# A change to a kernel

A Trainium2 kernel in Tile for eight cores. Each change is traced through the code before it is run; then its result is given, and at the end why.

## The inputs

From the reference program:

~~~python
kernel_name = 'mk_xattn_ffn_d2_seqx_r4_30d0ad'
~~~

The reference program's inputs, by name, type and shape, before any split over the cores:

~~~text
x: bfloat16 [4, 1024, 256]
ctx_768: bfloat16 [4, 77, 192]
L0_xattn_Wq: bfloat16 [256, 1024]
L0_xattn_Wk: bfloat16 [192, 1024]
L0_xattn_Wv: bfloat16 [192, 1024]
L0_xattn_Wo: bfloat16 [1024, 256]
L0_xattn_bo: bfloat16 [256]
L0_ffn_gate_w: bfloat16 [8, 256]
L0_ffn_W1: bfloat16 [8, 384, 256]
L0_ffn_W2: bfloat16 [8, 256, 192]
L0_ffn_Ws1: bfloat16 [768, 256]
L0_ffn_Ws2: bfloat16 [256, 384]
L1_xattn_Wq: bfloat16 [256, 256]
L1_xattn_bq: bfloat16 [256]
L1_xattn_Wk: bfloat16 [192, 256]
L1_xattn_bk: bfloat16 [256]
L1_xattn_Wv: bfloat16 [192, 256]
L1_xattn_bv: bfloat16 [256]
L1_xattn_Wo: bfloat16 [256, 256]
L1_xattn_bo: bfloat16 [256]
L1_xattn_ln_gamma: bfloat16 [256]
L1_xattn_ln_beta: bfloat16 [256]
L1_ffn_weight: bfloat16 [256, 256]
L1_ffn_bias: bfloat16 [256]
~~~

## The kernel

This version passes the check below. Parts that the changes do not touch are left out, as marked.

~~~python
import numpy as np
import ml_dtypes
from concourse import mybir
F32 = mybir.dt.float32
BF = mybir.dt.bfloat16
ACTF = mybir.ActivationFunctionType
ALU = mybir.AluOpType
AX = mybir.AxisListType
NK = 77
CW = 8 * NK
HB = 4 * NK
PADW = 128 + 2 * NK + 128
EPS = 1e-5
TBL_LN_EXP = 6
TBL_SILU = 18
TBL_COST = 1300.0
def input_shard_spec():
    b = ("core_a", "core_b")
    return {"x": (b, "hbm", None), "ctx_768": (b, None, None)}
class Thread:
    def __init__(self, gen, prio, t):
        self.gen, self.prio, self.t, self.req = gen, prio, t, None
        self.pend = t
class Planner:
    def __init__(self, slots):
        self.free = {"PE": 0.0, "ACT": 0.0, "DVE": 0.0, "POOL": 0.0, "SP": 0.0}
        self.slots = dict(slots)
        self.events = {}
        self.threads = []
        self.cur = None
        self.table = TBL_LN_EXP
        self.on_table = None
    def add(self, gen, prio, t=0.0):
        self.threads.append(Thread(gen, prio, t))
    def fire(self, name):
        self.events[name] = max(self.cur.t, self.cur.pend)
    def rel(self, tag):
        self.slots[tag] += 1
    def step(self, th):
        self.cur = th
        try:
            th.req = next(th.gen)
        except StopIteration:
            self.threads.remove(th)
    def start_of(self, th):
        r = th.req
        if r[0] == "op":
            t = max(th.t, self.free[r[1]])
            if r[1] == "ACT" and r[4] and r[4] != self.table:
                t += TBL_COST
            return t
        if r[0] == "acq":
            return th.t if self.slots[r[1]] > 0 else None
        if r[0] == "ev":
            return max(th.t, self.events[r[1]]) if r[1] in self.events else None
        if r[0] == "join":
            return max(th.t, th.pend)
        raise ValueError(r)
    def run(self):
        for th in list(self.threads):
            self.step(th)
        now = 0.0
        while self.threads:
            best = None
            for th in self.threads:
                s = self.start_of(th)
                if s is not None and (best is None or (s, th.prio) < best[0]):
                    best = ((s, th.prio), th)
            assert best is not None, [(t.prio, t.req) for t in self.threads]
            (s, _), th = best
            r = th.req
            now = max(now, s)
            if r[0] == "op":
                if r[1] == "ACT" and r[4] and r[4] != self.table:
                    self.table = r[4]
                    self.on_table(r[4])
                self.free[r[1]] = s + r[2]
                if r[5]:
                    th.pend = max(th.pend, s + r[2] + r[3])
                else:
                    th.t = s + r[2] + r[3]
            elif r[0] == "acq":
                self.slots[r[1]] -= 1
                th.t = max(s, now)
            else:
                th.t = s
            self.step(th)
def pe(cols, n=1, a=False):
    return ("op", "PE", n * max(25.0, cols * 0.46), 330.0, None, a)
def act(n, psum=True, tbl=None, a=False):
    return ("op", "ACT", (n + (61 if psum else 112)) / 1.2, 200.0, tbl, a)
def dve(n, mode=1, ptr=0, a=False):
    return ("op", "DVE", n / 0.96 / mode + 68 + 59 * ptr, 140.0, None, a)
def pool(n, a=False):
    return ("op", "POOL", 90 + n * 1.7, 120.0, None, a)
def acq(tag):
    return ("acq", tag)
def ev(name):
    return ("ev", name)
JOIN = ("join",)
def kernel(tc, ins, outs):
    nc = tc.nc
    V, S, G, T = nc.vector, nc.scalar, nc.gpsimd, nc.tensor
    out = outs[0]
# ... lines 105 to 122 left out
    wscr = nc.dram_tensor("w_scr", [2, 8, 256], BF)
    last_act = [None]
    tbl_ins = [None]
    def nosync(later, earlier, why):
        tc.add_manual_dep(
            later.ins,
            earlier.ins.name,
            mybir.DependencyInfo(mybir.DependencyClass.NoSync, mybir.DependencyReason.DATA),
            reason=why,
        )
    since_table = []
    def load_table(set_id):
        i = S.add_instruction(
            mybir.InstLoadActFuncSet(
                name=nc.get_next_instruction_name(),
                engine=mybir.EngineType.Activation,
                ins=[],
                outs=[],
                act_func_set_id=set_id,
            )
        )
        for e in since_table:
            nosync(i, e, "table order")
        since_table.clear()
        tbl_ins[0] = i
    def tab(i):
        nosync(i, tbl_ins[0], "table order")
        since_table.append(i)
        return i
    PL = Planner({"sc": 2, "tp": 2, "o": 2})
    PL.on_table = load_table
    load_table(TBL_LN_EXP)
    with (
        tc.sbuf_pool(name="w", bufs=1) as P,
        tc.sbuf_pool(name="wk", bufs=2) as W,
        tc.psum_pool(name="ps", bufs=1) as PS,
    ):
        _n = [0]
        def sb(shape, dt, name):
            return P.tile(shape, dt, name=name)
        def wk(shape, dt, tag, bufs=2):
            _n[0] += 1
            return W.tile(shape, dt, name=f"{tag}_{_n[0]}", tag=tag, bufs=bufs)
        def psum(tag, bufs, shape, dt):
            _n[0] += 1
            return PS.tile(shape, dt, name=f"{tag}_{_n[0]}", tag=tag, bufs=bufs)
        def sc_t():
            return psum("sc", 2, [128, 2, 512], F32)
        def tp_t(shape, dt):
            return psum("tp", 2, shape, dt)
        def o_t(shape):
            return psum("o", 2, shape, F32)
        kbd = sb([128, 8, 2 * NK], BF, "kbd")
        G.memset(kbd[:], 0.0)
# ... lines 177 to 181 left out
        G.memset(vbd1[:], 0.0)
        def load(eng, shape, dt, name, src, dst=None):
            t = sb(shape, dt, name)
            eng.dma_start(out=t[:], in_=src)
            return t
        def rows(nm, p):
            return ins[nm][:].rearrange("(k p) n -> p k n", p=p)
        SP, GP, AC = nc.sync, nc.gpsimd, nc.scalar
        x = load(SP, [128, 4, 256], BF, "x", ins["x"][0].rearrange("(p i) d -> p i d", i=4))
# ... lines 191 to 197 left out
        sel = load(GP, [8, CW], BF, "sel", sel_d[:])
        nc.gpsimd.dma_start(out=vo[104:105, 1, 4, :], in_=ins["L0_xattn_bo"][:].unsqueeze(0))
        gw = load(GP, [8, 256], BF, "gw", ins["L0_ffn_gate_w"][:])
        cf = load(GP, [128, 136], F32, "cf", cf_d[:])
        identf, hmask = cf[:, 0:128], cf[:, 128:136]
        ws1T = sb([128, 2, 768], BF, "ws1T")
        SP.dma_start_transpose(out=ws1T[:], in_=ins["L0_ffn_Ws1"][:])
        ws2T = sb([128, 3, 256], BF, "ws2T")
        SP.dma_start_transpose(out=ws2T[:], in_=ins["L0_ffn_Ws2"][:])
        w1T = sb([128, 2, 2, 1536], BF, "w1T")
        def load_w1(e):
            for yg in range(2):
                SP.dma_start_transpose(
                    out=w1T[:, :, yg, e * 192 : (e + 1) * 192],
                    in_=ins["L0_ffn_W1"][e, yg * 192 : (yg + 1) * 192, :],
                )
        for e in range(3):
            load_w1(e)
        w2 = sb([128, 2, 8, 192], BF, "w2")
# ... lines 217 to 233 left out
        brow = {}
        def load_row(nm):
            brow[nm] = load(SP, [128, 256], BF, "b_" + nm, ins[nm][:].partition_broadcast(128))
        load_row("L1_xattn_bk")
        hone = load(SP, [128, 5, 8], BF, "hone", hone_d[:])
        wq1 = load(SP, [128, 2, 256], BF, "wq1", rows("L1_xattn_Wq", 128))
        bqc = load(SP, [128, 2], BF, "bqc", ins["L1_xattn_bq"][:].rearrange("(k p) -> p k", p=128))
        wo1 = load(SP, [128, 2, 256], BF, "wo1", rows("L1_xattn_Wo", 128))
        for nm in ("L1_xattn_bq", "L1_xattn_bo", "L1_xattn_ln_gamma", "L1_xattn_ln_beta", "L1_ffn_bias"):
            load_row(nm)
        eps_t = sb([128, 1], F32, "eps_t")
        V.memset(eps_t[:], EPS)
        ones_f = sb([1, 128], F32, "ones_f")
        V.memset(ones_f[:], 1.0)
        NEN = 3
# ... lines 249 to 273 left out
        def rstd(src, bias=True, cost=1):
            l = wk([128, 1], F32, "lnv", 6)
            r = wk([128, 1], F32, "rstd", 8)
            yield act(1, False, TBL_LN_EXP)
            if bias:
                tab(S.activation(l[:], src, ACTF.Ln, bias=eps_t[:]))
            else:
                tab(S.activation(l[:], src, ACTF.Ln))
            yield act(1, False, TBL_LN_EXP)
            tab(S.activation(r[:], l[:], ACTF.Exp, scale=-0.5))
            return r
        def ln_stats(src):
            st = wk([128, 6], F32, "st", 6)
            mv = wk([128, 2], F32, "mv", 8)
            yield dve(256)
            V.bn_stats(st[:], src)
            yield dve(8)
            V.bn_aggr(mv[:], st[:])
            r = yield from rstd(mv[:, 1:2])
            return mv, r
        def ln_to_T(src, dstT, i, eng="ACT"):
            mv, r = yield from ln_stats(src)
            xn = wk([128, 256], BF, "xn", 4)
            yield dve(256, 2, 2)
            V.tensor_scalar(xn[:], src, mv[:, 0:1], r[:], ALU.subtract, ALU.mult)
            yield from transpose_pair(xn, dstT, i, eng)
        def transpose_pair(xn, dstT, i, eng="ACT"):
            yield acq("tp")
            yield pe(128, 2)
            tp = tp_t([128, 2, 128], BF)
            for k in range(2):
                T.transpose(tp[:, k], xn[:, k * 128 : (k + 1) * 128], ident[:])
            d = dstT[:, :, i * 128 : (i + 1) * 128]
            if eng == "ACT":
                yield act(256)
                S.copy(d, tp[:])
            else:
                yield dve(256)
                V.tensor_copy(d, tp[:])
            PL.rel("tp")
        def pre_ctx():
            yield ("op", "SP", 0.0, 2300.0, None, False)
            yield acq("tp")
            yield pe(128, 2)
            tp = tp_t([96, 2, NK + 1], BF)
            for k in range(2):
                T.transpose(tp[:, k, :NK], ctx[:, k * 96 : (k + 1) * 96], ident[:NK, :NK])
            yield dve(154)
            V.tensor_copy(ctxT[:], tp[:, :, :NK])
            PL.rel("tp")
            PL.fire("ctxT")
        def pre_kv(w_, is_v, t0):
            yield ("op", "SP", 0.0, t0, None, False)
            yield ev("ctxT")
            yield acq("sc")
            yield pe(NK, 16)
            kp = sc_t()
# ... lines 331 to 334 left out
            for hh in range(2):
                src = kp[hh * 64 : hh * 64 + 64, 0:2, 0:HB].rearrange("p b (a c) -> p b a c", c=NK)
                if is_v:
                    d = vbd[hh * 64 : hh * 64 + 64, :, 128 + hh * NK : 128 + (hh + 1) * NK]
                else:
                    d = kbd[hh * 64 : hh * 64 + 64, :, hh * NK : (hh + 1) * NK]
                d = d.rearrange("p (b a) c -> p b a c", b=2)
                sc_ = 1.0 if is_v else 0.125
                if hh:
                    yield act(CW, a=True)
                    S.mul(d, src, sc_)
                else:
                    yield dve(CW, a=True)
                    V.tensor_scalar(d, src, sc_, None, ALU.mult)
            yield JOIN
            PL.rel("sc")
            PL.fire("vbd" if is_v else "kbd")
        def pre_m(c, f):
            yield ("op", "SP", 0.0, 6000.0, None, False)
            yield ev("kbd")
            yield acq("sc")
            yield pe(154, 4)
            mp = sc_t()
# ... lines 358 to 367 left out
            if f:
                yield act(CW)
                S.copy(d, mp[:, :, 0:HB])
            else:
                yield dve(CW)
                V.tensor_copy(d, mp[:, :, 0:HB])
            PL.rel("sc")
            PL.fire(f"m{c}{f}")
        def pre_vo(c, j0, nj):
            yield ev("vbd")
            yield acq("sc")
            gl = []
            for j in range(j0, j0 + nj):
                r0 = j * 128
                rn = min(128, CW - r0)
                gl.append((j, r0, rn, [g for g in range(4) if g * 154 < r0 + rn and (g + 1) * 154 > r0]))
            yield pe(256, sum(len(g[3]) for g in gl))
            vp = sc_t()
# ... lines 386 to 395 left out
            if nj == 4:
                yield act(1024)
                S.copy(vo[:, c, j0 : j0 + 4].rearrange("p (b a) n -> p b a n", b=2), vp[:].rearrange("p b (a n) -> p b a n", a=2))
            else:
                yield dve(256)
                V.tensor_copy(vo[:104, c, 4], vp[:104, 0, 0:256])
            PL.rel("sc")
            PL.fire(f"vo{c}{j0}")
        def pre_x(i):
            yield ("op", "SP", 0.0, 2300.0, None, False)
            yield from ln_to_T(x[:, i], xnT, i)
            PL.fire(f"xn{i}")
        def pre_gate():
            yield ("op", "SP", 0.0, 15000.0, None, False)
            yield acq("tp")
            yield pe(64, 2)
            tp = tp_t([128, 2, 8], BF)
            for k in range(2):
                T.transpose(tp[:, k], gw[:, k * 128 : (k + 1) * 128], ident[:8, :8])
            yield dve(16)
            V.tensor_copy(gwT[:], tp[:])
            PL.rel("tp")
            PL.fire("gwT")
        def max_and_exp(bt, dst, scale=None):
            nm = wk([128, 8], BF, "nm", 4)
            yield dve(CW)
            V.tensor_reduce(
                nm[:].rearrange("p (b h) -> p b h", b=2),
                bt[:, :, 0:HB].rearrange("p b (h k) -> p b h k", k=NK),
                AX.X,
                ALU.max,
                negate=True,
            )
            yield acq("tp")
            yield pe(128)
            mt = tp_t([8, 128], BF)
            T.transpose(mt[:], nm[:], ident[:])
            mT = wk([8, 128], BF, "mT", 4)
            yield act(128)
            S.copy(mT[:], mt[:])
            PL.rel("tp")
            yield pe(HB, 2)
            for b_ in range(2):
                T.matmul(
                    bt[:, b_, 0:HB],
                    mT[:],
                    sel[:, b_ * HB : (b_ + 1) * HB],
                    start=False,
                    stop=True,
                    skip_group_check=True,
                )
            yield act(CW, True, TBL_LN_EXP)
            d = dst.rearrange("p (b n) -> p b n", b=2)
            if scale is None:
                tab(S.activation(d, bt[:, :, 0:HB], ACTF.Exp))
            else:
                tab(S.activation(d, bt[:, :, 0:HB], ACTF.Exp, scale=scale))
            PL.rel("sc")
        def to_eT(en):
            yield acq("tp")
            yield pe(128, 5)
            tp = tp_t([128, 5, 128], BF)
            for j in range(5):
                T.transpose(tp[:, j], en[:, j * 128 : (j + 1) * 128], ident[:])
            eT = wk([128, 5, 128], BF, "eT", 3)
            yield act(640)
            S.copy(eT[:], tp[:])
            PL.rel("tp")
            return eT
        NP = 4
        def attn0_chunk(i, c, o):
            yield ev(f"xn{i}")
            yield ev(f"m{c}0")
            yield ev(f"m{c}1")
            yield acq("sc")
            yield pe(HB, 4)
            bt = sc_t()
            for b_ in range(2):
                for k in range(2):
                    T.matmul(
                        bt[:, b_, 0:HB],
                        xnT[:, k, i * 128 : (i + 1) * 128],
                        m0[:, k, c, b_ * HB : (b_ + 1) * HB],
                        start=k == 0,
                        stop=k == 1,
                    )
            e = wk([128, CW], BF, "e", 3)
            yield from max_and_exp(bt, e[:])
            e3 = e[:].rearrange("p (h k) -> p h k", k=NK)
            sm = wk([128, 8], F32, "sm", 4)
            yield dve(CW)
            V.tensor_reduce(sm[:], e3, AX.X, ALU.add)
            rs = wk([128, 8], F32, "rs", 4)
            yield dve(90)
            V.reciprocal(rs[:], sm[:])
            en = en_buf[(i % NEN) * 2 + c]
            n3 = en[:, 0:CW].rearrange("p (h k) -> p h k", k=NK)
            rb = rs[:].unsqueeze(2).broadcast_to([128, 8, NK])
            yield pool(NP * NK, a=True)
            G.tensor_tensor(n3[:, 8 - NP :], e3[:, 8 - NP :], rb[:, 8 - NP :], ALU.mult)
            yield dve((8 - NP) * NK, a=True)
            V.tensor_tensor(n3[:, 0 : 8 - NP], e3[:, 0 : 8 - NP], rb[:, 0 : 8 - NP], ALU.mult)
            yield JOIN
            eT = yield from to_eT(en)
            yield ev(f"vo{c}0")
            yield ev(f"vo{c}4")
            if c == 0:
                yield acq("o")
                o[0] = o_t([128, 256])
            else:
                yield ev(f"o0_{i}")
            yield pe(256, 5)
            for j in range(5):
                T.matmul(o[0][:], eT[:, j], vo[:, c, j], start=c == 0 and j == 0, stop=c == 1 and j == 4)
            PL.fire(f"o{c}_{i}")
        def attn0_tail(i, o):
            yield ev(f"o1_{i}")
            yield dve(256)
            V.tensor_tensor(x1[:, i], o[0][:], x[:, i], ALU.add)
            PL.rel("o")
            yield from ln_to_T(x1[:, i], xn1T, i)
            PL.fire(f"xn1_{i}")
        def router(h):
            yield ev("gwT")
            for i in (2 * h, 2 * h + 1):
# ... lines 521 to 530 left out
            V.tensor_copy(lg[:], lp[:])
            PL.rel("tp")
            top = wk([128, 2, 8], F32, "top")
            for q_ in range(2):
                yield dve(8)
                V.max(top[:, q_], lg[:, q_])
            ls = wk([128, 2, 8], F32, "ls")
            yield dve(16)
# ... lines 539 to 541 left out
            tab(S.activation(le[:], ls[:], ACTF.Exp))
            rs = wk([128, 2], F32, "rrs")
            yield dve(16)
            V.tensor_reduce(rs[:], le[:], AX.X, ALU.add)
            yield dve(90)
            V.reciprocal(rs[:], rs[:])
            kp = wk([128, 2, 8], F32, "kp")
            yield dve(16)
# ... lines 550 to 553 left out
            yield dve(16)
            V.tensor_tensor(wd[:], kp[:], rs[:].unsqueeze(2).broadcast_to([128, 2, 8]), ALU.mult)
            yield acq("tp")
            yield pe(128, 2)
# ... lines 558 to 561 left out
            S.copy(wTh[h][:], tp[:].rearrange("p a b -> p (a b)"))
            PL.rel("tp")
            yield ("op", "SP", 600.0, 2000.0, None, False)
            nc.sync.dma_start(out=wscr[h], in_=wTh[h][:])
            yield ("op", "SP", 2000.0, 2500.0, None, False)
            for lo, t0, par in ((0, 0, 0), (0, 1, 0), (64, 0, 0), (64, 1, 1), (0, 2, 1), (64, 2, 1)):
                if t0 != 1:
# ... lines 569 to 572 left out
                    )
                else:
                    nc.sync.dma_start(
                        out=wb[h][lo : lo + 64, 1::3, :],
# ... lines 577 to 580 left out
        def ffn_w1(t, k, yg):
            if t < 3:
                c0 = yg * 384 + t * 128
                return ws1T[:, k, c0 : c0 + 128]
            u = t - 3
            return w1T[:, k, yg, u * 128 : (u + 1) * 128]
        def ffn_group(h, gi, acc):
            g = groups[gi]
            n = len(g)
            for i in (2 * h, 2 * h + 1):
                yield ev(f"xn1_{i}")
            yield ("op", "SP", 0.0, 0.0, None, False)
            yield acq("sc")
            yield pe(256, 4 * n)
            hp = sc_t()
            for q_, t in enumerate(g):
                for yg in (1, 0):
                    for k in range(2):
                        T.matmul(
                            hp[:, yg, q_ * 256 : (q_ + 1) * 256],
                            ffn_w1(t, k, yg),
                            xn1T[:, k, h * 256 : (h + 1) * 256],
                            start=k == 0,
                            stop=k == 1,
                        )
            sg = wk([128, 512], BF, "sg", 3)
            yield act(256 * n, True, TBL_SILU)
            tab(S.activation(sg[:, 0 : 256 * n], hp[:, 1, 0 : 256 * n], ACTF.Silu))
            a2 = wk([128, 512], BF, "a2", 3)
            yield dve(256 * n)
            V.tensor_tensor(a2[:, 0 : 256 * n], hp[:, 0, 0 : 256 * n], sg[:, 0 : 256 * n], ALU.mult)
            PL.rel("sc")
            ex = [q_ for q_, t in enumerate(g) if t >= 3]
            if ex:
                yield ev(f"wb{h}")
                c0, c1 = ex[0] * 256, (ex[-1] + 1) * 256
                t0 = g[ex[0]] - 3
                yield dve(c1 - c0, 2)
                V.tensor_tensor(
                    a2[:, c0:c1],
                    a2[:, c0:c1],
                    wb[h][:, t0 : t0 + len(ex), :].rearrange("p a b -> p (a b)"),
                    ALU.mult,
                )
            if gi == 0:
                yield acq("o")
                acc[0] = o_t([128, 2, 256])
                V.memset(acc[0][:], 0.0)
            else:
                yield ev(f"acc{h}_{gi-1}")
            yield pe(256, 2 * n)
            for q_, t in enumerate(g):
                w2s = ws2T[:, t] if t < 3 else w2T[:, t - 3]
                for i in range(2):
                    T.matmul(
                        acc[0][:, i],
                        a2[:, q_ * 256 + i * 128 : q_ * 256 + (i + 1) * 128],
                        w2s,
                        start=False,
                        stop=t == 14,
                        skip_group_check=True,
                    )
            PL.fire(f"acc{h}_{gi}")
        def ffn_tail(h, acc):
            yield ev(f"acc{h}_7")
            for q_ in range(2):
                i = 2 * h + q_
                yield dve(256)
                V.tensor_tensor(x2[:, i], acc[0][:, q_], x1[:, i], ALU.add)
                PL.fire(f"x2_{i}")
            PL.rel("o")
        def pre1():
            yield ("op", "SP", 0.0, 22000.0, None, False)
            yield ev("ctxT")
            yield acq("sc")
            yield pe(256, 2)
            kp1 = sc_t()
# ... lines 658 to 679 left out
            )
            PL.rel("sc")
            hm_b = hmask.unsqueeze(2).broadcast_to([128, 8, NK])
            for f in range(2):
# ... lines 684 to 694 left out
            yield dve(1)
            V.tensor_scalar(kss[:], kss[:], 1e-24, None, ALU.max)
            kl = wk([NK, 1], F32, "kl", 1)
            yield act(1, False, TBL_LN_EXP)
# ... lines 699 to 741 left out
        def scale_chain(src, tag):
            t_ = wk([128, 1], F32, tag + "t", 1)
            V.tensor_reduce(t_[:], src, AX.X, ALU.max)
            V.tensor_scalar(t_[:], t_[:], 1e-12, None, ALU.max)
            V.reciprocal(t_[:], t_[:])
            s_ = wk([128, 1], F32, tag + "s", 1)
            V.tensor_scalar(s_[:], t_[:], 448.0, 448.0, ALU.mult, ALU.min)
            i_ = wk([128, 1], F32, tag + "i", 1)
            V.reciprocal(i_[:], s_[:])
            return s_, i_
        def quant(dst, src, asrc, s_, shape, tag):
            t_ = wk(shape, F32, tag + "t", 2)
            V.tensor_scalar(t_[:], asrc, s_[:], 1.5 * 2.0**14, ALU.mult, ALU.max)
            w_ = wk(shape, F32, tag + "w", 2)
            V.scalar_tensor_tensor(w_[:], src, s_[:], t_[:], ALU.mult, ALU.add)
            V.tensor_tensor(w_[:], w_[:], t_[:], ALU.subtract)
            V.tensor_scalar(dst, w_[:], 448.0, -448.0, ALU.min, ALU.max)
        wq_state = {}
        def pre_w():
            yield ("op", "SP", 0.0, 24000.0, None, False)
            wabs = wk([128, 1], F32, "wabs", 1)
            yield dve(512)
            V.tensor_reduce(wabs[:], wf[:], AX.XY, ALU.max, apply_absolute_value=True)
            yield acq("tp")
            yield pe(512)
            tp = tp_t([1, 128], F32)
            T.transpose(tp[:], wabs[:], identf)
            row = wk([1, 1], F32, "wrow", 1)
            yield dve(128)
            V.tensor_reduce(row[:], tp[:], AX.X, ALU.max)
            PL.rel("tp")
            yield acq("tp")
            yield pe(25)
            bc = tp_t([128, 1], F32)
            T.matmul(bc[:], ones_f[:], row[:], start=True, stop=True)
            yield dve(1, a=True)
            s_, i_ = scale_chain(bc[:], "ws")
            PL.rel("tp")
            wq_state["i"] = i_
            awf = wk([128, 2, 256], F32, "awf", 1)
            yield act(512, False)
            S.activation(awf[:], wf[:], ACTF.Abs, scale=2.0**20)
            wqz = wk([128, 2, 256], BF, "wqz", 1)
            yield dve(2000)
            quant(wqz[:], wf[:], awf[:], s_, [128, 2, 256], "qw")
            yield acq("tp")
            yield pe(128, 4)
            tp = tp_t([128, 2, 2, 128], BF)
            for o_ in range(2):
                for k in range(2):
                    T.transpose(tp[:, k, o_], wqz[:, o_, k * 128 : (k + 1) * 128], ident[:])
            yield act(512)
            S.copy(wfT[:].rearrange("p k (o c) -> p k o c", o=2), tp[:])
            PL.rel("tp")
            PL.fire("wfT")
        st1 = [dict() for _ in range(4)]
        def l1_head(i):
            yield ev(f"x2_{i}")
            st = st1[i]
            st["x2b"] = x2b = wk([128, 256], F32, "x2b", 4)
            yield pool(256, a=True)
            G.tensor_tensor(x2b[:], x2[:, i], brow["L1_xattn_ln_beta"][:], ALU.add)
            yield from ln_to_T(x2[:, i], xn2T, i)
            PL.fire(f"xn2_{i}")
            yield acq("tp")
            yield pe(128, 4)
            qp = tp_t([128, 2, 128], F32)
            for f in range(2):
                for k in range(2):
                    T.matmul(
                        qp[:, f],
                        wq1[:, k, f * 128 : (f + 1) * 128],
                        xn2T[:, k, i * 128 : (i + 1) * 128],
                        start=k == 0,
                        stop=k == 1,
                    )
            yield act(256)
            for f in range(2):
                S.activation(qT[:, f, i * 128 : (i + 1) * 128], qp[:, f], ACTF.Identity, bias=bqf[:, f : f + 1])
            PL.rel("tp")
            PL.fire(f"qT_{i}")
        def l1_q(i):
            yield ev(f"xn2_{i}")
            st = st1[i]
            yield acq("o")
            yield pe(256, 2)
            qp = o_t([128, 256])
            for k in range(2):
                T.matmul(qp[:], xn2T[:, k, i * 128 : (i + 1) * 128], wq1[:, k], start=k == 0, stop=k == 1)
            q = wk([128, 256], F32, "q", 2)
            yield dve(256)
            V.tensor_tensor(q[:], qp[:], brow["L1_xattn_bq"][:], ALU.add)
            PL.rel("o")
            qsq = wk([128, 256], F32, "qsq")
            qss = wk([128, 1], F32, "qss", 4)
            yield act(256, False)
            S.activation(qsq[:], q[:], ACTF.Square, accum_out=qss[:])
            yield dve(1)
            V.tensor_scalar(qss[:], qss[:], 1e-24, 16.0, ALU.max, ALU.mult)
            st["qr"] = yield from rstd(qss[:], bias=False)
            PL.fire(f"qr_{i}")
            st["qbo"] = qbo = wk([128, 256], F32, "qbo", 3)
            yield pool(256)
            G.tensor_tensor(qbo[:], q[:], brow["L1_xattn_bo"][:], ALU.add)
            PL.fire(f"qbo_{i}")
        def l1_chunk(i, f, o):
            yield ev("pre1")
            yield ev(f"qT_{i}")
            yield acq("sc")
            yield pe(HB, 2)
            bt = sc_t()
            kf = kbd1[:, f].rearrange("p h k -> p (h k)")
            for b_ in range(2):
                T.matmul(
                    bt[:, b_, 0:HB],
                    qT[:, f, i * 128 : (i + 1) * 128],
                    kf[:, b_ * HB : (b_ + 1) * HB],
                    start=True,
                    stop=True,
                )
            yield ev(f"qr_{i}")
            en = en_buf[(i % NEN) * 2 + f]
            yield from max_and_exp(bt, en[:, 0:CW], st1[i]["qr"][:])
            eT = yield from to_eT(en)
            if f == 0:
                yield acq("o")
                o[0] = o_t([128, 16, 17])
            else:
                yield ev(f"p0_{i}")
            yield pe(51, 5)
            for j in range(5):
                h0 = j * 128 // NK
                h1 = min(j * 128 + 127, CW - 1) // NK + 1
                T.matmul(
                    o[0][:, f * 8 + h0 : f * 8 + h1, :],
                    eT[:, j],
                    vb1[:, f, j, h0:h1, :],
                    start=f == 0 and j == 0,
                    stop=f == 1 and j == 4,
                    skip_group_check=True,
                )
            PL.fire(f"p{f}_{i}")
        def l1_tail(i, o):
            yield ev(f"p1_{i}")
            st = st1[i]
            rs = wk([128, 16], F32, "rs1", 2)
            yield dve(90)
            V.reciprocal(rs[:], o[0][:, :, 16])
            on = wk([128, 16, 16], BF, "on", 2)
            yield dve(256)
            V.tensor_tensor(on[:], o[0][:, :, 0:16], rs[:].unsqueeze(2).broadcast_to([128, 16, 16]), ALU.mult)
            PL.rel("o")
            yield acq("tp")
            yield pe(128, 2)
            tp = tp_t([128, 2, 128], BF)
            onf = on[:].rearrange("p h d -> p (h d)")
            for k in range(2):
                T.transpose(tp[:, k], onf[:, k * 128 : (k + 1) * 128], ident[:])
            oT = wk([128, 2, 128], BF, "oT", 2)
            yield act(256)
            S.copy(oT[:], tp[:])
            PL.rel("tp")
            yield acq("o")
            yield pe(256, 2)
            o2 = o_t([128, 256])
            for k in range(2):
                T.matmul(o2[:], oT[:, k], wo1[:, k], start=k == 0, stop=k == 1)
            yield ev(f"qbo_{i}")
            y = wk([128, 256], F32, "y")
            yield dve(256)
            V.tensor_tensor(y[:], o2[:], st["qbo"][:], ALU.add)
            PL.rel("o")
            mv, r = yield from ln_stats(y[:])
            yield dve(256, 2, 2)
            V.tensor_scalar(y[:], y[:], mv[:, 0:1], r[:], ALU.subtract, ALU.mult)
            eng, ee = (G, pool) if i < 3 else (V, dve)
            yield ee(256)
            eng.tensor_tensor(y[:], y[:], brow["L1_xattn_ln_gamma"][:], ALU.mult)
            yield ee(256)
            eng.tensor_tensor(x3[:, i], y[:], st["x2b"][:], ALU.add)
            mv, r = yield from ln_stats(x3[:, i])
            yield dve(256, 2, 2)
            V.tensor_scalar(z[:, i], x3[:, i], mv[:, 0:1], r[:], ALU.subtract, ALU.mult)
            yield dve(256)
            V.tensor_reduce(am[:, i : i + 1], z[:, i], AX.X, ALU.max, apply_absolute_value=True)
            PL.fire(f"am_{i}")
            if i < 3:
                yield from z_T(i)
        def z_T(i):
            yield acq("tp")
# ... lines 932 to 940 left out
            yield JOIN
            PL.rel("tp")
            G_ = brow["L1_ffn_bias"]
            yield pool(256)
# ... lines 945 to 954 left out
        PL.add(pre_kv(wv, True, 5500.0), 20)
        for c in range(2):
            PL.add(pre_vo(c, 0, 4), 21 + c)
            PL.add(pre_vo(c, 4, 1), 21 + c)
        PL.add(pre_gate(), 300)
        os_ = [[None] for _ in range(4)]
        for i in range(4):
            for c in range(2):
                PL.add(attn0_chunk(i, c, os_[i]), 100 + 10 * i + c)
            PL.add(attn0_tail(i, os_[i]), 100 + 10 * i + 5)
        accs = [[None], [None]]
        for h in range(2):
            PL.add(router(h), 101 + 20 * h)
            for gi in range(8):
                PL.add(ffn_group(h, gi, accs[h]), 500 + 100 * h + gi)
            PL.add(ffn_tail(h, accs[h]), 500 + 100 * h)
        PL.add(pre1(), 460)
        PL.add(pre_w(), 470)
        o1_ = [[None] for _ in range(4)]
        for i in range(4):
            b = 800 + 20 * i
            PL.add(l1_head(i), b)
            PL.add(l1_q(i), b + 1)
            for f in range(2):
                PL.add(l1_chunk(i, f, o1_[i]), b + 2 + f)
            PL.add(l1_tail(i, o1_[i]), b + 5)
        PL.run()
        am1 = wk([128, 1], F32, "am1", 1)
        V.tensor_reduce(am1[:], am[:], AX.X, ALU.max)
        tp = tp_t([1, 128], F32)
        T.transpose(tp[:], am1[:], identf)
        mine = sb([1, 1], F32, "mine")
        V.tensor_reduce(mine[:], tp[:], AX.X, ALU.max)
        every = sb([1, 8, 1], F32, "every")
        V.tensor_copy(every[:, :, 0], am[0:1, 2:3].broadcast_to([1, 8]))
        with tc.collective(replica_groups=[list(range(8))], shared_outs=[every[:]], sems=1) as cc:
            (recv,) = cc.sems
            inc = cc.remote_dma_broadcast_einops(every[:], mine[:], remote_sem=recv, repeat="R p f -> S p R f")
            cc.wait_inc(recv, inc, acquire=[every[:]])
        def drive(gen):
            for _ in gen:
                pass
        PL.cur = Thread(None, 0, 0)
        drive(z_T(3))
        bc = tp_t([128, 8], F32)
# ... lines 1000 to 1004 left out
        res = sb([128, 4, 256], BF, "res")
        for h in range(2):
            sl = slice(h * 256, (h + 1) * 256)
            quant(zq[:, :, sl], zT[:, :, sl], az[:, :, sl], s_, [128, 2, 256], "qw")
            for i in (2 * h, 2 * h + 1):
                fo = o_t([128, 256])
                for k in range(2):
                    T.matmul(fo[:], zq[:, k, i * 128 : (i + 1) * 128], wfT[:, k], start=k == 0, stop=k == 1)
                V.scalar_tensor_tensor(res[:, i], fo[:], comb[:], x3[:, i], ALU.mult, ALU.add)
        gath = sb([128, 8, 1024], BF, "gath")
        V.tensor_copy(gath[0:1, :, 0:1], every[:])
        with tc.collective(replica_groups=[list(range(8))], shared_outs=[gath[:]], sems=1) as cc:
            (recv,) = cc.sems
            inc = cc.remote_dma_broadcast_einops(
                gath[:], res[:].rearrange("p i d -> p (i d)"), remote_sem=recv, repeat="R p f -> S p R f"
            )
            cc.wait_inc(recv, inc, acquire=[gath[:]])
        for r in range(8):
            nc.sync.dma_start(
                out=out[r // 2, (r % 2) * 512 : (r % 2 + 1) * 512, :].rearrange("(p i) d -> p (i d)", i=4),
                in_=gath[:, r],
            )
~~~

## The check

Each version is built for the chip and then run in the instruction-level simulator with its race detector on. The run must end, and the outputs must be finite and agree with the reference within bounds. A version can fail by a data race, a semaphore race, a deadlock, NaN or inf, wrong values, a read of memory that it has not written, or a refusal by the build. The simulator fills memory that was never written with NaN and refuses most reads of bytes that still belong to an earlier tile. Tile gives a tile its slot at its first write; tiles of one tag take their slots in the order in which the code first writes them, while other ready work may be reordered; a deadlock over slots is found when the kernel is built.

## Change 1, to the kernel above

~~~diff
--- before.py
+++ after.py
@@ -14,6 +14,8 @@
 TBL_LN_EXP = 6
 TBL_SILU = 18
 TBL_COST = 1300.0
+TBL_WAIT = 600.0
+WINDOW = 80.0
 def input_shard_spec():
     b = ("core_a", "core_b")
     return {"x": (b, "hbm", None), "ctx_768": (b, None, None)}
@@ -47,7 +49,7 @@
         if r[0] == "op":
             t = max(th.t, self.free[r[1]])
             if r[1] == "ACT" and r[4] and r[4] != self.table:
-                t += TBL_COST
+                t = max(t, th.t + TBL_WAIT) + TBL_COST
             return t
         if r[0] == "acq":
             return th.t if self.slots[r[1]] > 0 else None
@@ -61,13 +63,18 @@
             self.step(th)
         now = 0.0
         while self.threads:
-            best = None
+            best, cand = None, []
             for th in self.threads:
                 s = self.start_of(th)
-                if s is not None and (best is None or (s, th.prio) < best[0]):
-                    best = ((s, th.prio), th)
-            assert best is not None, [(t.prio, t.req) for t in self.threads]
-            (s, _), th = best
+                if s is not None:
+                    cand.append((s, th.prio, th))
+            assert cand, [(t.prio, t.req) for t in self.threads]
+            best = min(cand, key=lambda c: c[:2])
+            eng = best[2].req[1] if best[2].req[0] == "op" else None
+            if eng:
+                near = [c for c in cand if c[2].req[0] == "op" and c[2].req[1] == eng and c[0] <= best[0] + WINDOW]
+                best = min(near, key=lambda c: (c[1], c[0]))
+            s, _, th = best
             r = th.req
             now = max(now, s)
             if r[0] == "op":
@@ -86,13 +93,13 @@
                 th.t = s
             self.step(th)
 def pe(cols, n=1, a=False):
-    return ("op", "PE", n * max(25.0, cols * 0.46), 330.0, None, a)
+    return ("op", "PE", n * max(25.0, cols * 0.53), 200.0, None, a)
 def act(n, psum=True, tbl=None, a=False):
-    return ("op", "ACT", (n + (61 if psum else 112)) / 1.2, 200.0, tbl, a)
+    return ("op", "ACT", (n + (61 if psum else 112)) / 1.2, 170.0, tbl, a)
 def dve(n, mode=1, ptr=0, a=False):
     return ("op", "DVE", n / 0.96 / mode + 68 + 59 * ptr, 140.0, None, a)
 def pool(n, a=False):
-    return ("op", "POOL", 90 + n * 1.7, 120.0, None, a)
+    return ("op", "POOL", 90 + n * 1.85, 150.0, None, a)
 def acq(tag):
     return ("acq", tag)
 def ev(name):
@@ -481,6 +488,7 @@
                     )
             e = wk([128, CW], BF, "e", 3)
             yield from max_and_exp(bt, e[:])
+            PL.cur.prio += 100
             e3 = e[:].rearrange("p (h k) -> p h k", k=NK)
             sm = wk([128, 8], F32, "sm", 4)
             yield dve(CW)
@@ -862,6 +870,7 @@
             yield ev(f"qr_{i}")
             en = en_buf[(i % NEN) * 2 + f]
             yield from max_and_exp(bt, en[:, 0:CW], st1[i]["qr"][:])
+            PL.cur.prio += 60
             eT = yield from to_eT(en)
             if f == 0:
                 yield acq("o")
@@ -961,10 +970,10 @@
         for i in range(4):
             for c in range(2):
                 PL.add(attn0_chunk(i, c, os_[i]), 100 + 10 * i + c)
-            PL.add(attn0_tail(i, os_[i]), 100 + 10 * i + 5)
+            PL.add(attn0_tail(i, os_[i]), 50 + i)
         accs = [[None], [None]]
         for h in range(2):
-            PL.add(router(h), 101 + 20 * h)
+            PL.add(router(h), 60 + h)
             for gi in range(8):
                 PL.add(ffn_group(h, gi, accs[h]), 500 + 100 * h + gi)
             PL.add(ffn_tail(h, accs[h]), 500 + 100 * h)
@@ -972,13 +981,14 @@
         PL.add(pre_w(), 470)
         o1_ = [[None] for _ in range(4)]
         for i in range(4):
-            b = 800 + 20 * i
-            PL.add(l1_head(i), b)
-            PL.add(l1_q(i), b + 1)
+            PL.add(l1_head(i), 720 + i)
+            PL.add(l1_q(i), 730 + i)
             for f in range(2):
-                PL.add(l1_chunk(i, f, o1_[i]), b + 2 + f)
-            PL.add(l1_tail(i, o1_[i]), b + 5)
-        PL.run()
+                PL.add(l1_chunk(i, f, o1_[i]), 800 + 10 * i + f)
+            PL.add(l1_tail(i, o1_[i]), 700 + i)
+        engs = mybir.EngineType
+        with tc.manual_schedule(engines={engs.PE, engs.Activation, engs.DVE, engs.Pool}):
+            PL.run()
         am1 = wk([128, 1], F32, "am1", 1)
         V.tensor_reduce(am1[:], am[:], AX.X, ALU.max)
         tp = tp_t([1, 128], F32)
~~~

### Trace

**Step 1. Hunks in order.**
- `TBL_WAIT`, `WINDOW`: two planner constants, no buffer.
- `start_of`: an ACT request that needs another table starts at `max(t, th.t + TBL_WAIT) + TBL_COST`.
- `run`: among requests for one engine within 80 ns of the earliest, the lowest priority number wins.
- `pe`, `act`, `pool`: new cost figures.
- `PL.cur.prio += 100` in `attn0_chunk` and `+= 60` in `l1_chunk`, after the exponent. Tags and buffers involved include `e`, `eT`, `en_buf`, `o`.
- Priorities: `attn0_tail` 50+i, `router` 60+h, `l1_head` 720+i, `l1_q` 730+i, `l1_chunk` 800+10i+f, `l1_tail` 700+i.
- `PL.run()` inside `tc.manual_schedule` for PE, ACT, DVE and Pool. No shape, index, operand or `bufs` value changes.

**Step 2. Planner mechanics.** Is `near` ever empty, or is `PL.cur` wrong at the new lines? `best` itself satisfies `c[0] <= best[0] + WINDOW`, so `near` holds at least one entry. `min(cand, key=lambda c: c[:2])` compares only numbers. `step` sets `self.cur = th` before `next`, and `yield from max_and_exp` resumes in the same thread, so `PL.cur.prio += 100` changes its own chunk. These lines close the question.

**Step 3. Data order in the new trace.** Can a consumer be emitted before its producer? Each `ev(name)` blocks until `fire`, and `fire` stands after the emitting lines, for example `PL.fire(f"xn{i}")` after `ln_to_T`. Tile builds dependencies from the trace and inserts the semaphores, so VectorE read-after-write and PSUM bank exclusion stay covered. No explicit semaphore is touched.

**Step 4. PSUM tags.** `sc` is acquired before `sc_t()` and released after the last access, as in `PL.rel("sc")` after the exponent. With two slots, bt2 takes the slot of bt0 only after exp0 has been emitted. `tp` and `o` follow the same pattern. In `pre_w`, `PL.rel("tp")` follows `scale_chain(bc[:], "ws")`. A fixed order therefore never puts a third live tile before the release of the first.

**Step 5. Can the planner itself run out of candidates?** An `l1_chunk` holds `sc` while it waits for `qr_i`, and `l1_q` needs `o`, one slot of which `acc1` may hold until its groups obtain `sc`. For an `acq` the start is `th.t`. The eight groups of h=1 wait from `xn1_3`, earlier than any `qT_i`, so they obtain `sc` before any L1 chunk. The circular wait does not form, and the assert stays quiet.

**Step 6. SBUF rings without `acq`.** The planner does not model these. In a fixed engine order a ring write that waits for a reader emitted later is fatal only if that reader sits behind something that needs the write. Candidates are `a2` (3), `e` (3), `eT` (3), `qbo` (3) and `y` (2).

**Step 7. `a2`.** The write `V.tensor_tensor(a2[...], hp..., sg...)` precedes `yield ev(f"wb{h}")`, and `sc` has already been released. If groups 1, 2 and 3 wait for `wb0` and group 4 writes `a2`, DVE blocks on the slot of group 1, whose multiply by `wb` comes later on DVE. Is this reached? The SP requests put `wb0` about 7.1 µs after the router's arithmetic, so near 10 µs after `xn1_1`. Attention heads asked for `sc` earlier and take it first. The remaining attention tails, the router and `pre_w` (priority 470, `dve(2000)` about 2.15 µs) all beat 500 on DVE. Silu also pays 1900 ns when the table differs. Four to five `a2` writes before `wb0` look unlikely, though `groups` and part of `router` are left out. For h=1, eight groups of h=0 come first, so `wb1` has time.

**Step 8. `e` and the raised tails.** Heads have priorities 100 to 131, and sums 200 to 231. One head is roughly: bt matmul 850, maximum 850, transpose 340, copy 330, correction 530, exponent 730, about 3.6 µs per slot, two slots. Each head uses 710 ns of DVE, and each tail about 710+162+390. exp5 needs the `e` slot of chunk 2, freed by the multiply of chunk 2. With chunks 0 and 1 exponentiated near 2.7 µs, exp5 comes near 9.8 µs. DVE time in between, less four maxima, is about 4.3 µs, against 3.8 µs for three tails plus part of `attn0_tail(0)`.

If exp5 precedes the multiply of chunk 2, a loop needs a further link, such as the `xn` of tail 0 on DVE before that multiply and its `rstd` on ACT after exp5. The margin is narrow. ACT also carries eT copies of 584 ns and `vo` copies, which delay the heads and widen it. Latency between stages lets tails into DVE gaps. This stays the main possible fault, not a shown one.

**Step 9. `eT` and `vo`.** Could the fourth `eT` copy sit on ACT before the `vo` copy that the first matmul needs? `pre_vo` asks for `sc` at the time of `vbd`, while chunks ask after the two `m` events of their own `c`. `vo` copies are thus emitted about when the first heads run, well before a fourth `eT`. Parts of `pre_kv` and `pre_vo` are left out.

**Step 10. `qbo` and `y`.** `l1_q(3)` may put `qbo` of row 3 on Pool before the `y` add of row 0 on DVE. Pool then waits, but that add needs `qbo` of row 0 and PE, ACT and DVE work, nothing on Pool after it. It is a stall, not a cycle. For `y`, row 2 would have to write before row 0 is normalised, about 1.2 µs after its add. That looks unlikely, but priority 700 for row 0 and the two `o` slots do not close it.

**Step 11. `en_buf`.** Index `(i % NEN) * 2 + c` makes row 3 rewrite row 0's buffer. Row 0's transposes must be emitted first. After the exponent an L1 chunk needs only `tp` and PE, and `acq` serves the oldest request, so row 0 is not passed by three rows. In attention, row 0's tail (200) precedes row 3's tail (230). The padding columns are not rewritten.

**Step 12. Tables.** `load_table` runs at the moment the planner changes table, before the step that emits the activation, and `nosync(i, tbl_ins[0], ...)` points backwards in the trace. A fixed ACT order agrees with these edges. The Trainium skill's ScalarE page says that a function missing from the active set gives a wrong result without a fault. Here each tabled activation follows its load.

**Step 13. Weighing.** Shapes, indices and operands do not change, so wrong numbers, races and uninitialised reads could come from the diff only through the changed order of emission, looked at in Steps 3 and 11. The one serious risk is a build-time slot cycle under fixed order, first at `e` (Step 8), then at `a2` (Step 7). Neither is shown by the estimates. The riskiest access is the exponent into a reused `e` slot, kept in step by the two-slot `yield acq("sc")`. The forecast is a pass, with deadlock the clear alternative.

Verdict before the run: it passes the check (chance of passing: 57 in 100).

### Result

The version deadlocked.

~~~text
concourse.bass_interp.DeadlockException: Deadlock detected!
Tile a2_192_905 (needed by I-921, InstTensorTensor from kernel.py::619) is waiting for a slot of tag 'a2' of pool 'wk' (bufs=3); all of that tag's slots are held by a2_166_805, a2_175_836, a2_191_903.
Tile sc_195_922 (needed by I-923, InstMatmult from kernel.py::607) is waiting for a slot of tag 'sc' of pool 'ps' (bufs=2); all of that tag's slots are held by sc_181_861, sc_193_907.
If the tiles on a line above must be live at the same time, raise bufs= for their tag or give some of them another tag.
Core 0, ins I-924, InstMatmult from kernel.py::607 deadlocked waiting for instruction I-923, InstMatmult from kernel.py::607 to start in instruction I-924
Core 0, ins I-925, InstMatmult from kernel.py::607 deadlocked waiting for instruction I-924, InstMatmult from kernel.py::607 to start in instruction I-925
Core 0, ins I-929, InstMatmult from kernel.py::607 deadlocked waiting for instruction I-928, InstMatmult from kernels/tile_own_1
~~~

## Trying a fix

Step 7 found it: under the fixed DVE order from `tc.manual_schedule`, I-921's first write of a2_192_905 precedes whatever would free a2_166_805, a2_175_836 or a2_191_903. Matmul I-923 lacks an `sc` slot behind it. The message is cut. `a2` needs planner slots, released after its matmuls.

~~~diff
--- before.py
+++ after.py
@@ -157,5 +157,5 @@
         since_table.append(i)
         return i
-    PL = Planner({"sc": 2, "tp": 2, "o": 2})
+    PL = Planner({"sc": 2, "tp": 2, "o": 2, "a2": 3, "e": 3, "eT": 3, "y": 2})
     PL.on_table = load_table
     load_table(TBL_LN_EXP)
@@ -460,4 +460,5 @@
             PL.rel("sc")
         def to_eT(en):
+            yield acq("eT")
             yield acq("tp")
             yield pe(128, 5)
@@ -487,4 +488,5 @@
                         stop=k == 1,
                     )
+            yield acq("e")
             e = wk([128, CW], BF, "e", 3)
             yield from max_and_exp(bt, e[:])
@@ -505,4 +507,5 @@
             V.tensor_tensor(n3[:, 0 : 8 - NP], e3[:, 0 : 8 - NP], rb[:, 0 : 8 - NP], ALU.mult)
             yield JOIN
+            PL.rel("e")
             eT = yield from to_eT(en)
             yield ev(f"vo{c}0")
@@ -516,4 +519,5 @@
             for j in range(5):
                 T.matmul(o[0][:], eT[:, j], vo[:, c, j], start=c == 0 and j == 0, stop=c == 1 and j == 4)
+            PL.rel("eT")
             PL.fire(f"o{c}_{i}")
         def attn0_tail(i, o):
@@ -615,4 +619,5 @@
             yield act(256 * n, True, TBL_SILU)
             tab(S.activation(sg[:, 0 : 256 * n], hp[:, 1, 0 : 256 * n], ACTF.Silu))
+            yield acq("a2")
             a2 = wk([128, 512], BF, "a2", 3)
             yield dve(256 * n)
@@ -649,4 +654,5 @@
                         skip_group_check=True,
                     )
+            PL.rel("a2")
             PL.fire(f"acc{h}_{gi}")
         def ffn_tail(h, acc):
@@ -849,5 +855,5 @@
             st["qr"] = yield from rstd(qss[:], bias=False)
             PL.fire(f"qr_{i}")
-            st["qbo"] = qbo = wk([128, 256], F32, "qbo", 3)
+            st["qbo"] = qbo = wk([128, 256], F32, "qbo", 4)
             yield pool(256)
             G.tensor_tensor(qbo[:], q[:], brow["L1_xattn_bo"][:], ALU.add)
@@ -890,4 +896,5 @@
                     skip_group_check=True,
                 )
+            PL.rel("eT")
             PL.fire(f"p{f}_{i}")
         def l1_tail(i, o):
@@ -917,4 +924,5 @@
                 T.matmul(o2[:], oT[:, k], wo1[:, k], start=k == 0, stop=k == 1)
             yield ev(f"qbo_{i}")
+            yield acq("y")
             y = wk([128, 256], F32, "y")
             yield dve(256)
@@ -929,4 +937,5 @@
             yield ee(256)
             eng.tensor_tensor(x3[:, i], y[:], st["x2b"][:], ALU.add)
+            PL.rel("y")
             mv, r = yield from ln_stats(x3[:, i])
             yield dve(256, 2, 2)
~~~

Each write of `a2`, `e`, `eT` or `y` is now emitted only after the last access to a freed slot, so its wait points backwards in every engine order. `qbo` has a slot per row for 1 KiB more per partition. The new risk is the planner's assert: groups hold `sc` while waiting for `a2`. The router needs no `sc`, and older requests are served first, so a pass is likelier; rings such as `xn` or `mv` remain ungated. Chance of passing: 66 in 100.

The patched version was refused by the build.

~~~text
ValueError: Not enough space for pool "wk" with 49.8125 kb per partition, max_allocated=0 in MemoryType.SB. There was 49.59375 kb per partition left
Pool allocated at kernel.py:164
~~~

### A second try, on top of the first

The run shows nothing yet about the `a2` fault: the first patch fell short on space, so the build refused it before any slot order could be tried. Pool `wk` asked for 49.8125 kb per partition with 49.59375 kb left, 0.21875 kb too much. The only line of the patch that adds bytes is the fourth `qbo` buffer: a [128, 256] F32 tile takes 256 * 4 = 1024 bytes per partition, so three buffers bring the pool to 48.8125 kb. The planner slots for `a2`, `e`, `eT` and `y` take no memory. The repair returns `qbo` to three buffers and gives it the same treatment without space: a slot is acquired before the Pool add that writes it and released after the `y` add, its last reader.

~~~diff
--- before.py
+++ after.py
@@ -157,5 +157,5 @@
         since_table.append(i)
         return i
-    PL = Planner({"sc": 2, "tp": 2, "o": 2, "a2": 3, "e": 3, "eT": 3, "y": 2})
+    PL = Planner({"sc": 2, "tp": 2, "o": 2, "a2": 3, "e": 3, "eT": 3, "y": 2, "qbo": 3})
     PL.on_table = load_table
     load_table(TBL_LN_EXP)
@@ -855,5 +855,6 @@
             st["qr"] = yield from rstd(qss[:], bias=False)
             PL.fire(f"qr_{i}")
-            st["qbo"] = qbo = wk([128, 256], F32, "qbo", 4)
+            yield acq("qbo")
+            st["qbo"] = qbo = wk([128, 256], F32, "qbo", 3)
             yield pool(256)
             G.tensor_tensor(qbo[:], q[:], brow["L1_xattn_bo"][:], ALU.add)
@@ -928,4 +929,5 @@
             yield dve(256)
             V.tensor_tensor(y[:], o2[:], st["qbo"][:], ALU.add)
+            PL.rel("qbo")
             PL.rel("o")
             mv, r = yield from ln_stats(y[:])
~~~

The pool now needs 48.8125 kb of 49.59375 kb, so the refusal goes. `l1_q` waits for `qbo` after firing `qr_i` and releasing `o`, so it blocks no chunk, and row 3 can only wait for an earlier row's `y` add. What stays untested is the order of the gates: the planner's assert if groups hold both `sc` slots while `a2` waits, or a slot cycle at an ungated ring such as `xn`. A pass remains the likelier outcome. Chance of passing: 70 in 100.

The patched version passed the check.

The pass confirms that counting slots in the planner, within the space left, removes the deadlock; no chip ran it. It cures the fault with three `a2` buffers. A group may now hold `sc` while waiting for `a2`. The second try's "it blocks no chunk" is too strong: `l1_tail` waits for `qbo_{i}` while it holds an `o` slot, which a chunk with `f == 0` also needs. The `e`, `eT`, `y` and `qbo` gates are not proven singly, and `q` stays uncounted. "The router needs no `sc`" guessed at left-out lines.

## Why change 1 failed

In a fixed engine order, a tile write that waits for a slot blocks everything behind it on its engine, so nothing that frees the slot may stand behind that write, directly or through other waits. This follows from `tc.manual_schedule` and the deadlock message. Here DVE waits at I-921, a write of a fourth `a2` tile, and PE waits at I-923, an FFN matmul without an `sc` slot. The readers of `a2` include the second FFN matmuls on PE, and an FFN group frees `sc` only by its `a2` write on DVE, so the two waits can hold each other. The message does not print which readers stand behind I-921 and I-923, so that link is inferred. Before the change Tile was free to reorder other ready work, and the same three `a2` buffers passed.

On a chip. The build stops while the instructions are being ordered, so no program exists and nothing reaches a chip.

The trace in hindsight. Step 7 quoted the right write, then closed with "Four to five `a2` writes before `wb0` look unlikely", resting on estimated times and on heads taking `sc` first, neither traced. It followed only the `wb` wait. The matmuls also wait on `ev(f"acc{h}_{gi-1}")`, so one late group keeps later groups' `a2` held, while `PL.rel("sc")` has already let new groups start. Its claim that the tails, the router and `pre_w` "all beat 500 on DVE" is too strong: in `run`, priority decides only among requests within `WINDOW`, 80 ns, of the earliest one.

Step 4 is sound for `sc` alone, but a slot release emitted behind a blocked engine does not arrive. Step 5 left the order of groups and chunks unproved: it passed over the SP request that each group makes before `acq("sc")`, which the router's SP requests can delay. Step 6's list left out `xn`, `q`, `on` and `oT`, among other rings without `acq` that the patched version still does not count. It also left out `sg`, whose last reader is emitted before `PL.rel("sc")`, so the two `sc` slots bound it.

Step 8 named `e` as the main risk. The patched version counts it, but no run shows whether the failing order would have locked there. Step 13's claim that the two-slot `yield acq("sc")` keeps `e` in step is false: `max_and_exp` releases `sc` once the exponent is emitted, while the sum and the multiplies have still to read `e`. Step 8's transpose is 128 × 0.53 + 200, about 268 ns, not 340; the total stays near 3.6 µs.

To carry over. When a change fixes engine order from a planner, check for every reused tile tag that no reader which frees a slot stands, directly or through other waits, behind the write that needs the slot. It is enough to acquire the tag in the planner before its first write and release it after its last reader is emitted, to bound it by a tag so treated, or to give every tile its own slot. A reader emitted later that depends on nothing behind the waiting write makes only a stall. Estimated times do not close an uncounted ring.
